# A change to a kernel

A Trainium2 kernel in raw Bass. Each change is traced through the code before it is run; then its result is given, and at the end why.

## The inputs

From the reference program:

~~~python
kernel_name = 'mk_gnn_resnorm_d4_gnn_r64_2d95d7'
~~~

The reference program's inputs, by name, type and shape:

~~~text
x: float32 [100000, 128]
src: int32 [50000]
dst: int32 [50000]
edge_attr_18: float32 [50000, 18]
edge_attr_54: float32 [50000, 54]
edge_weight: float32 [50000]
L0_gnn_W: float32 [256, 128]
L0_gnn_b: float32 [128]
L1_gnn_lin_W: float32 [128, 128]
L1_gnn_lin_b: float32 [128]
L1_gnn_f1_W1: float32 [64, 54]
L1_gnn_f1_W2: float32 [128, 64]
L1_gnn_f2_W1: float32 [64, 18]
L1_gnn_f2_W2: float32 [128, 64]
L1_gnn_conv1_rel_W: float32 [128, 128]
L1_gnn_conv1_rel_b: float32 [128]
L1_gnn_conv1_root_W: float32 [128, 128]
L1_gnn_conv2_rel_W: float32 [128, 128]
L1_gnn_conv2_rel_b: float32 [128]
L1_gnn_conv2_root_W: float32 [128, 128]
L1_gnn_lin1_W: float32 [128, 128]
L1_gnn_lin1_b: float32 [128]
L1_gnn_lin2_W: float32 [128, 128]
L1_gnn_lin2_b: float32 [128]
L1_gnn_cat_W: float32 [128, 256]
L1_gnn_cat_b: float32 [128]
L1_gnn_norm_w: float32 [128]
L1_gnn_norm_b: float32 [128]
L1_gnn_norm_ms: float32 [128]
L1_gnn_lins_W: float32 [3, 128, 128]
L1_gnn_lins_b: float32 [3, 128]
L1_gnn_final_W: float32 [128, 128]
L1_gnn_final_b: float32 [128]
L2_gnn_W: float32 [128, 128]
L2_gnn_b: float32 [128]
L3_gnn_W: float32 [128, 128]
L3_gnn_b: float32 [128]
L3_gnn_gamma: float32 [128]
L3_gnn_beta: float32 [128]
~~~

## The kernel

This version passes the check below. Parts that the changes do not touch are left out, as marked.

~~~python
import concourse.bass as bass
from concourse import mybir
from contextlib import ExitStack
F32 = mybir.dt.float32
BF16 = mybir.dt.bfloat16
I32 = mybir.dt.int32
ALU = mybir.AluOpType
ACT = mybir.ActivationFunctionType
P = 128
H = 128
G = 4
BLK = G * P
# ... lines 13 to 21 left out
DMA = 16
# ... lines 23 to 28 left out
    def sem(name):
        held.append(nc.alloc_semaphore(name=f"{phase}_{name}"))
        return held[-1]
    ctx.callback(clear)
    return sem
class Turn:
    def __init__(self, q, slot, unroll):
        self.q, self.slot, self.unroll = q, slot, unroll
    @property
    def b(self):
        return self.q * self.unroll + self.slot
# ... lines 40 to 42 left out
    def of(self, ring):
        return self.slot % ring
    def round(self, ring):
        return self.q * (self.unroll // ring) + self.slot // ring
    def back(self, lag):
        k = self.slot - lag
        return Turn(self.q + k // self.unroll, k % self.unroll, self.unroll)
    def pair(self):
        return Turn(self.q, self.slot // 2, self.unroll // 2)
    def twice(self, i):
        return Turn(self.q, 2 * self.slot + i, 2 * self.unroll)
    def live(self, n):
        return not self.fixed or 0 <= self.b < n
    def past(self, n):
        return not self.fixed or self.b >= n
# ... lines 58 to 65 left out
def after(eng, sem, count, most=None):
    if isinstance(count, int):
        count = count if most is None else min(count, most)
        if count <= 0:
            return
    eng.wait_ge(sem, count)
def landed(ring, i, parts=1):
    turns = i // ring if isinstance(i, int) else i.round(ring)
    return (turns + 1) * (DMA * parts)
def live(i, n):
    return 0 <= i < n
# ... lines 77 to 85 left out
def turn_squares(nc, out, rows):
    return nc.vector.transpose(out, rows.rearrange("p j (c k) -> p c j k", c=4))
def store_squares(sp, table, turned, sem):
    sp.dma_start(table, turned).then_inc(sem, DMA)
def load_squares(sp, turned, table, sem):
# ... lines 91 to 96 stand in the diff
    return bank[:, :, :].rearrange("p j f -> p (j f)")
def to4(row):
    return row[:, :].unsqueeze(1).broadcast_to([P, G, H])
# ... lines 100 to 131 left out
def transpose4(nc, bank, rows, ident):
    for j in range(G):
        i = nc.tensor.transpose(bank[:, j, :], rows[:, j, :], ident[:, :])
    return i
def split_row(nc, s, row3, part, rest, then):
    then(nc.vector.tensor_copy(part[:, :], rest[:, 0, :]))
    then(nc.vector.tensor_tensor(rest[:, 1, :], rest[:, 0, :], part[:, :], ALU.subtract))
    then(nc.vector.tensor_scalar(row3, part[:, :], s["ident"][0:3, 0:1], None, ALU.mult))
    then(nc.vector.tensor_copy(part[:, :], rest[:, 1, :]))
    then(nc.vector.tensor_tensor(rest[:, 0, :], rest[:, 1, :], part[:, :], ALU.subtract))
    then(nc.vector.scalar_tensor_tensor(row3, part[:, :], s["ident"][0:3, 1:2], row3, ALU.mult, ALU.add))
    then(nc.vector.scalar_tensor_tensor(row3, rest[:, 0, :], s["ident"][0:3, 2:3], row3, ALU.mult, ALU.add))
def build(nc, a, out, n_nodes):
    NB = a["x"].shape[0] // BLK
# ... lines 146 to 160 left out
    with ExitStack() as top:
        def sb(name, shape, dt=F32):
            return top.enter_context(nc.sbuf_tensor(name, shape, dt))
        s = dict(
# ... lines 165 to 168 left out
            ident=sb("ident", [P, P]), eps=sb("eps", [P, 2]), ones=sb("ones", [1, P]), half=sb("minus_half", [P, 32]),
            w0=sb("w0", [P, 2, H]), wsum=sb("w0_sum", [P, H]), wneg=sb("w0_neg", [P, H]), b0=sb("b0_row", [P, H]),
            lin=sb("lin", [P, H]), A1=sb("A1", [P, H]), R1=sb("R1", [P, H]), A2=sb("A2", [P, H]), R2=sb("R2", [P, H]),
# ... lines 172 to 207 left out
def setup(nc, a, tab, s, first, arrivals, ring, EB, NB):
    with ExitStack() as ctx:
        def sb(name, shape, dt=F32):
            return ctx.enter_context(nc.sbuf_tensor(name, shape, dt))
        sem = phase_semaphores(nc, ctx, "setup")
# ... lines 213 to 255 left out
        loads = [(s["w0"][:, :, :], a["L0_gnn_W"].rearrange("(s k) o -> k s o", s=2)),
                 (s["lin"][:, :], a["lin_T"]), (s["cat"][:, :, :], a["cat_T"].rearrange("(s k) o -> k s o", s=2)),
# ... lines 258 to 323 left out
        def _(pool):
            nc.gpsimd.memset(f2w1[:, :], 0.0).then_inc(pads_cleared, 1)
            nc.gpsimd.memset(s["ident"][:, :], 0.0).then_inc(consts, 1)
# ... lines 327 to 331 left out
            nc.gpsimd.affine_select(out=s["ident"][:, :], in_=s["ident"][:, :], compare_op=ALU.not_equal, fill=1.0,
# ... lines 333 to 343 left out
        def _(pe):
            pe.wait_ge(masks, 5)
            pe.wait_ge(consts, 6)
            nc.tensor.matmul(ps_k[:, 0, :], pre[:, W - 1:W], s["ident"][:, :], start=True, stop=True)
            nc.tensor.matmul(ps_k[:, 1, :], cntA[:, W - 1:W], s["ident"][:, :], start=True, stop=True).then_inc(linked, 1)
# ... lines 349 to 362 left out
            for c in range(4):
                i = nc.tensor.transpose(ps_d[:, c, :], cnt_t[:, c, :], s["ident"][0:KC, 0:KC])
# ... lines 365 to 420 left out
def nodes01(nc, a, tab, s, first, arrivals, ring, to_edges1, NB, EB):
    with ExitStack() as ctx:
        def sb(name, shape, dt=F32):
            return ctx.enter_context(nc.sbuf_tensor(name, shape, dt))
        def ps(name):
            return ctx.enter_context(nc.psum_tensor(name, [P, G, P], F32))
        sem = phase_semaphores(nc, ctx, "nodes01", sum(arrivals.values(), []))
        def col(c):
# ... lines 429 to 435 stand in the diff
        run, xdT = sb("p_run", [P, 2, BLK]), sb("p_xdT", [P, 2, BLK])
        ve, oe, oeT = sb("p_ve", [P, 2, G, H]), sb("p_oe", [P, 2, G, H]), sb("p_oeT", [P, 2, BLK])
        C = 3 * G
# ... lines 439 to 441 left out
        bank_t, bank_o, bank_l, bank_u, bank_h, bank_r, bank_s, bank_e = (ps(f"p_ps{i}") for i in range(8))
        x_in, xs_in, xd_in, pen_in = (arrivals[m] for m in ("x_in", "xs_in", "xd_in", "pen_in"))
        saved = [sem(f"saved{i}") for i in range(2)]
        default_chain, b2_split, b2_copied, sdeg_split, sdeg_stored = (
# ... lines 446 to 454 stand in the diff
        s_turned, xd_turned, xd_copied, scanned, e_product, e_biased, e_summed, e_applied, mapped = (
            sem(m) for m in ("s_turned", "xd_turned", "xd_copied", "scanned", "e_product", "e_biased", "e_summed",
                             "e_applied", "mapped"))
# ... lines 458 to 464 stand in the diff
            return lo, C if q.back(1).live(EB) else 2 * G
        block = ctx.enter_context(nc.Block())
        @block.sync
        def _(sp):
            def slots(n):
                return slice(n % 4, n % 4 + 2)
            for t in range(0, NB + 12, 2):
                m = t // 2
                if 4 <= t < NB:
                    after(sp, summed, t - 2)
# ... lines 475 to 481 left out
                if live(n, NB):
                    sp.wait_ge(applied, n + 2)
# ... lines 484 to 497 left out
                        if b % 2 == 0:
                            load_row_pair(sp, ring["cont"][:, b:b + 2, :], tab["cont"], b // 2, to_edges1["cont_in"][b // 2])
                if t == NB + 2:
# ... lines 501 to 511 stand in the diff
                        for k in range(3):
                            sp.dma_start(s["b2x36"][9 * j + 3 * k:9 * j + 3 * k + 3, j, :],
                                         s["b2x3"][:, 0, :]).then_inc(b2_copied, DMA)
# ... lines 515 to 526 left out
        def _(pool):
# ... lines 528 to 552 left out
            for t in range(QB + 1):
                if t == QB:
                    pool.wait_ge(mapped, DMA * G * EB)
                    homes(0)
                    homes(1)
                e = t
                if live(e, EB):
                    map_rows(e, range(0, 2))
                    after(pool, r_added[0], 2 * e - 5)
                    after(pool, s_turned, e - 1)
                    if e >= 1:
                        rows_spaced(xs[:, e % 2], s["src"][:, e * G:(e + 1) * G], xs_in[e % 2])
                    map_rows(e, range(2, G))
                q = Turn(0, t - 1, 1 << 16)
                if q.live(QB):
                    lo, hi = batch(q)
                    pool.wait_ge(guarded, q.b + 1)
                    after(pool, applied, 2 * (q.b - 1), NB)
                    after(pool, e_applied, q.b - 2)
                    nc.gpsimd.tensor_tensor(rs[:, q.of(2), lo:hi], guard[:, q.of(2), lo:hi], s["half"][:, lo:hi],
                                            ALU.pow).then_inc(rooted, 1)
# ... lines 574 to 584 left out
        @block.tensor
        def _(pe):
            def bank_t_left(t):
# ... lines 588 to 595 stand in the diff
                e = t.pair().back(1)
                even = t.slot % 2 == 0
                if t.live(NB):
# ... lines 599 to 611 stand in the diff
                                     start=True, stop=True).then_inc(u_done1, 1)
                    after(pe, h2_ready, n.b)
                    nc.tensor.matmul(flat(bank_u), s["R2"][:, :], xx[:, n.of(4), :],
                                     start=True, stop=True).then_inc(u_done2, 1)
                if t.live(NB):
                    pe.wait_ge(x_copied, t.b + 1)
                    after(pe, biased, t.b)
                    for j in range(G):
# ... lines 620 to 638 stand in the diff
                    transpose4(nc, bank_s, xs[:, e.of(2)], s["ident"]).then_inc(s_turned, 1)
                if not even and e.live(EB):
                    pe.wait_ge(scanned, e.b + 1)
                    pe.wait_ge(xd_copied, e.b + 1)
                    after(pe, e_biased, e.b)
                    for j in range(G):
                        nc.tensor.matmul(bank_e[:, j, :], xdT[:, e.of(2), tile(j)], s["wsum"][:, :], start=True, stop=False)
# ... lines 646 to 652 stand in the diff
                    after(pe, r0_ready, n.b)
                    nc.tensor.matmul(flat(bank_h), s["cat"][:, 0, :], h1[:, n.of(2), :], start=True, stop=False)
                    nc.tensor.matmul(flat(bank_h), s["cat"][:, 1, :], h2[:, n.of(2), :],
# ... lines 656 to 678 stand in the diff
        def _(act):
            def residual(i, n):
                act.wait_ge(r_done[i], n.b + 1)
                after(act, r_added[i], n.b)
                nc.scalar.activation(act_out[i][:, :], flat(bank_r), ACT.Silu, bias=col(LS0 + i)).then_inc(r_act[i], 1)
            def step(t):
                even = t.slot % 2 == 0
                if t.live(NB):
# ... lines 687 to 717 stand in the diff
                if even and e.live(EB):
                    act.wait_ge(xd_turned, e.b + 1)
                    after(act, e_product, e.b - 1)
                    nc.scalar.activation(xdT[:, e.of(2), :], flat(bank_t), ACT.Copy).then_inc(xd_copied, 1)
                q = t.pair().back(1)
                e = q.back(1)
                if even == (t.fixed and t.b >= NB) and e.live(EB):
                    act.wait_ge(scaled, q.b + 1)
                    if e.past(2):
                        act.wait_ge(e_saved[e.of(2)], landed(2, e.back(2)))
# ... lines 728 to 737 stand in the diff
                    nc.scalar.activation(xx[:, n.of(4), :], flat(bank_l), ACT.Silu, bias=col(LIN_B)).then_inc(active, 1)
            staggered(act, FIRST, NB, STEPS, UNROLL, step)
        @block.vector
        def _(dve):
            def residual(i, n):
                dve.wait_ge(r_act[i], n.b + 1)
                if i < 2:
                    after(dve, r_done[i + 1], n.b - 1)
                    after(dve, r_added[i + 1], n.b - 1)
                elif n.past(4):
                    dve.wait_ge(h_saved[n.pair().of(2)], landed(2, n.pair().back(2)))
                nc.vector.tensor_tensor(hs[i + 1][:, n.of(4 if i == 2 else 2), :], act_out[i][:, :], hs[i][:, n.of(2), :],
                                        ALU.add).then_inc(r_added[i], 1)
# ... lines 751 to 760 stand in the diff
                if n.live(NB):
                    c = n.slot % 2 * G
                    dve.wait_ge(product, n.b + 1)
                    after(dve, applied, n.b - 3)
                    nc.vector.tensor_tensor(v[:, n.of(4)], bank_o[:, :, :], to4(s["b0"]), ALU.add).then_inc(biased, 1)
                    dve.wait_ge(biased, n.b + 1)
                    dve.wait_ge(x_in[q.of(2)], landed(2, q))
                    nc.vector.scalar_tensor_tensor(v[:, n.of(4)], v[:, n.of(4)], 0.0, x[:, n.of(4)],
                                                   ALU.max, ALU.add).then_inc(summed, 1)
                q = t.pair().back(1)
                if even and q.live(QB):
                    lo, hi = batch(q)
                    dve.wait_ge(rooted, q.b + 1)
                    after(dve, applied, 2 * (q.b - 1), NB)
                    after(dve, e_applied, q.b - 2)
                    nc.vector.scalar_tensor_tensor(nm[:, q.of(2), lo:hi], st[:, q.of(2), lo:hi, MEAN_OF], -1.0,
                                                   rs[:, q.of(2), lo:hi], ALU.mult, ALU.mult).then_inc(scaled, 1)
                n, q = t, t.pair()
                if n.live(NB):
                    c = n.slot % 2 * G
# ... lines 781 to 787 stand in the diff
                if even and n.live(EB):
                    dve.wait_ge(e_applied, n.b + 1)
                    if n.past(2):
                        dve.wait_ge(squares_saved[n.of(2)], landed(2, n.back(2)))
                    turn_squares(nc, oeT[:, n.of(2), :], oe[:, n.of(2)]).then_inc(e_squared, 1)
                if even and e.live(EB):
                    dve.wait_ge(s_turned, e.b + 1)
                    dve.wait_ge(pen_in[e.of(2)], landed(2, e))
                    after(dve, scanned, e.b)
                    after(dve, e_product, e.b - 1)
                    nc.vector.tensor_tensor_scan(run[:, e.of(2), :], pen[:, e.of(2), :], flat(bank_s),
                                                 initial=run[:, 1 - e.of(2), BLK - 1:BLK] if e.past(1) else 0.0,
                                                 op0=ALU.add, op1=ALU.min).then_inc(scanned, 1)
                if not even and e.live(EB):
# ... lines 802 to 808 stand in the diff
                    after(dve, r_added[0], n.b - 1)
                    nc.vector.scalar_tensor_tensor(hs[0][:, n.of(2), :], flat(bank_h), col(CAT_B), xx[:, n.of(4), :],
                                                   ALU.add, ALU.add).then_inc(r0_ready, 1)
                q = t.pair()
                if not even and e.live(EB):
                    dve.wait_ge(e_biased, e.b + 1)
                    dve.wait_ge(xd_in[e.of(2)], landed(2, e, G))
# ... lines 816 to 818 left out
                    after(dve, scaled, q.b - 1)
                    stats_of(nc, st[:, q.of(2), 2 * G:C], ve[:, e.of(2)]).then_inc(counted, 1)
                if not even and q.live(QB):
                    lo, hi = batch(q)
                    dve.wait_ge(counted, 3 * q.b + 2 if q.live(EB) else 3 * EB)
                    after(dve, rooted, q.b - 1)
                    nc.vector.tensor_scalar(guard[:, q.of(2), lo:hi], st[:, q.of(2), lo:hi, SQUARES], 1.0 / H, LN_EPS,
                                            ALU.mult, ALU.add).then_inc(guarded, 1)
# ... lines 827 to 873 left out
            staggered(dve, FIRST, NB, STEPS, UNROLL, step_and_more)
def edges1(nc, a, tab, s, ring, to_edges1, h_saved, NB, EB, LAST):
    with ExitStack() as ctx:
        def sb(name, shape, dt=F32):
            return ctx.enter_context(nc.sbuf_tensor(name, shape, dt))
        def ps(name):
            return ctx.enter_context(nc.psum_tensor(name, [P, G, P], F32))
        sem = phase_semaphores(nc, ctx, "edges1", sum(to_edges1.values(), []))
# ... lines 882 to 886 left out
        xT, xs, xx = sb("q_xT", [P, 2, BLK]), sb("q_xs", [P, 2, BLK]), sb("q_xx", [P, 2, BLK])
# ... lines 888 to 901 left out
        bank_t, bank_l, bank_f1, bank_f2, bank_u1, bank_u2, bank_h, bank_r = (ps(f"q_ps{i}") for i in range(8))
# ... lines 903 to 906 left out
        (turned, copied, lined_g, lined_o, active_g, active_o, f_ready, mul1, mul2, scanned1, scanned2, u_done1, u_done2,
         h1_ready, h2_ready, cat_done, r0_ready, masked, e_counted, n_masked, n_counted) = (sem(m) for m in (
             "turned", "copied", "lined_g", "lined_o", "active_g", "active_o", "f_ready", "mul1", "mul2", "scanned1",
# ... lines 910 to 913 left out
        r_done, r_act, r_added = ([sem(f"{m}{i}") for i in range(3)] for m in ("r_done", "r_act", "r_added"))
        MASK_AT, DENSE_AT, DENSE_LAG = 5, 8, 1
        STEPS = EB + 3
# ... lines 917 to 928 left out
        def _(sp):
# ... lines 930 to 933 left out
            for t in range(EB + 10):
# ... lines 935 to 964 left out
                if live(e, EB):
                    sp.wait_ge(r_added[2], e + 1)
                    sp.dma_start(tab["eT"][e], hs[3][:, e % 4, :]).then_inc(h_saved[e % 4], DMA)
        @block.gpsimd
        def _(pool):
# ... lines 970 to 975 left out
            for t in range(EB + 2):
# ... lines 977 to 981 left out
                if e >= 2 and live(e, EB):
                    pool.wait_ge(homes_in[e % 4], landed(4, e, G))
                    if e >= 4:
                        pool.wait_ge(turned, turned_before(e - 4) + 1)
# ... lines 986 to 1001 left out
        def _(pe):
            def step(t):
                before = turned_before(t)
                if t.live(EB):
                    pe.wait_ge(rows_in[t.of(4)], landed(4, t, G))
                    after(pe, copied, before)
                    transpose4(nc, bank_t, rows[:, t.of(4)], s["ident"]).then_inc(turned, 1)
# ... lines 1009 to 1015 left out
                if n.live(EB):
                    pe.wait_ge(active_o, n.b + 1)
                    after(pe, h1_ready, n.b)
                    nc.tensor.matmul(flat(bank_u1), s["R1"][:, :], xx[:, n.of(2), :], start=True, stop=False)
# ... lines 1020 to 1022 left out
                if t.live(EB):
                    pe.wait_ge(copied, before + 1)
                    after(pe, active_o, t.b)
                    nc.tensor.matmul(flat(bank_l), s["lin"][:, :], xT[:, t.of(2), :],
                                     start=True, stop=True).then_inc(lined_g, 1)
                n = t.back(2)
                if n.live(EB):
                    pe.wait_ge(r_added[0], n.b + 1)
# ... lines 1031 to 1033 left out
                if n.live(EB):
                    after(pe, h2_ready, n.b)
                    nc.tensor.matmul(flat(bank_u2), s["R2"][:, :], xx[:, n.of(2), :], start=True, stop=False)
# ... lines 1037 to 1039 left out
                if t.live(EB):
                    pe.wait_ge(ea_in[t.of(4)], landed(4, t, 2))
# ... lines 1042 to 1056 left out
                if n.live(EB):
                    pe.wait_ge(r_added[1], n.b + 1)
                    nc.tensor.matmul(flat(bank_r), s["lins"][:, 2, :], hs[2][:, n.of(2), :],
                                     start=True, stop=True).then_inc(r_done[2], 1)
                if t.live(EB):
                    pe.wait_ge(own_in[t.of(4)], landed(4, t, 4))
                    pe.wait_ge(active_g, t.b + 1)
                    nc.tensor.matmul(flat(bank_l), s["lin"][:, :], by_row(flat(own[:, t.of(4)])),
                                     start=True, stop=True).then_inc(lined_o, 1)
                if t.fixed and t.b == MASK_AT:
                    pe.wait_ge(compared, NC + 1)
                    for half, chunks in enumerate((range(0, 4), range(4, 7))):
# ... lines 1069 to 1073 left out
                        i.then_inc(turned, 1)
            staggered(pe, FIRST, LOOP_TO, STEPS, UNROLL, step)
        @block.scalar
        def _(act):
# ... lines 1078 to 1081 left out
            def step(t):
                before = turned_before(t)
                if t.live(EB):
                    act.wait_ge(turned, before + 1)
                    after(act, lined_g, t.b - 1)
                    nc.scalar.activation(xT[:, t.of(2), :], flat(bank_t), ACT.Copy).then_inc(copied, 1)
# ... lines 1088 to 1095 left out
                if t.live(EB):
                    act.wait_ge(lined_g, t.b + 1)
                    after(act, mul2, t.b - 1)
                    nc.scalar.activation(xs[:, t.of(2), :], flat(bank_l), ACT.Silu, bias=col(LIN_B)).then_inc(active_g, 1)
# ... lines 1100 to 1109 left out
                if t.live(EB):
                    act.wait_ge(lined_o, t.b + 1)
                    after(act, r0_ready, t.b - 1)
                    nc.scalar.activation(xx[:, t.of(2), :], flat(bank_l), ACT.Silu, bias=col(LIN_B)).then_inc(active_o, 1)
                if t.fixed and t.b == MASK_AT:
                    act.wait_ge(turned, before + 2)
                    nc.scalar.activation(mask16[:, 0:4, :], bank_t[0:MC, 0:4, :], ACT.Copy).then_inc(copied, 1)
                    act.wait_ge(turned, before + 3)
                    nc.scalar.activation(mask16[:, 4:7, :], bank_t[0:MC, 0:3, :], ACT.Copy).then_inc(copied, 1)
            staggered(act, FIRST, LOOP_TO, STEPS, UNROLL, step)
        @block.vector
        def _(dve):
            def residual(i, n):
# ... lines 1123 to 1129 left out
                elif n.past(4):
                    dve.wait_ge(h_saved[n.of(4)], landed(4, n.back(4)))
                    after(dve, masked, n.b - 3)
                nc.vector.tensor_tensor(hs[i + 1][:, n.of(4 if i == 2 else 2), :], act_out[i][:, :], hs[i][:, n.of(2), :],
                                        ALU.add).then_inc(r_added[i], 1)
            def mask_pair(m):
                for n in (m.twice(0), m.twice(1)):
                    dve.wait_ge(hn_in[m.of(2)], landed(2, m))
                    dve.wait_ge(nmask_in[m.of(2)], landed(2, m))
# ... lines 1139 to 1163 left out
            def step(t):
# ... lines 1165 to 1171 left out
                if n.live(EB):
                    dve.wait_ge(r_added[2], n.b + 1)
                    dve.wait_ge(ends_in[n.pair().of(2)], landed(2, n.pair()))
# ... lines 1175 to 1209 left out
                if t.live(EB):
                    dve.wait_ge(cont_in[t.pair().of(2)], landed(2, t.pair()))
# ... lines 1212 to 1237 left out
def nodes23(nc, tab, s, ring, to_edges2, h_saved, NB, EB, LAST):
    with ExitStack() as ctx:
        def sb(name, shape, dt=F32):
            return ctx.enter_context(nc.sbuf_tensor(name, shape, dt))
        def ps(name):
            return [ctx.enter_context(nc.psum_tensor(f"{name}{i}", [P, G, P], F32)) for i in range(2)]
        sem = phase_semaphores(nc, ctx, "nodes23", h_saved)
# ... lines 1245 to 1261 left out
        bank_n, bank_t, bank_o = ps("r_ps_n"), ps("r_ps_t"), ps("r_ps_o")
# ... lines 1263 to 1323 left out
        def _(pool):
            nc.gpsimd.memset(guard[:, :, :], 1.0).then_inc(cleared, 1)
            nc.gpsimd.memset(zeros3[:, :], 0.0).then_inc(cleared, 1)
            for t in range(TAIL):
                u = t - 1
                if live(u, EB):
# ... lines 1330 to 1332 left out
                    for n in (2 * u, 2 * u + 1):
                        i, c = item(n), n % 2 * G
                        if u >= 3:
                            pool.wait_ge(y_saved[u % 3], landed(3, u - 3))
# ... lines 1337 to 1340 left out
                    if u >= 3:
                        pool.wait_ge(ye_saved[u % 3], landed(3, u - 3))
# ... lines 1343 to 1361 left out
        def _(pe):
            pe.wait_ge(shifted, 1)
            nc.tensor.matmul(bank_row[:, :], tv3[:, :], s["fin"][:, :], start=True, stop=True).then_inc(row_product, 1)
            def norm(i):
                pe.wait_ge((he_in if i % 3 == 2 else h_in)[i // 3 % 2], landed(2, i // 3))
# ... lines 1367 to 1381 left out
            def layer2_turn(n):
                pe.wait_ge(y_ready, item(n) + 1)
                after(pe, copied, n - 1)
                transpose4(nc, bank_t[n % 2], y[:, item(n) % 9], s["ident"]).then_inc(turned, 1)
            def layer2(n):
# ... lines 1387 to 1393 left out
                i_mm.then_inc(product, 1)
# ... lines 1395 to 1411 left out
        def _(act):
            act.wait_ge(chain, 5)
            nc.scalar.activation(c1(SD), c1(V2), ACT.Sqrt, bias=s["eps"][:, 0:1]).then_inc(std_done, 1)
            def square(t, c):
                i = 3 * t + c // G
                act.wait_ge(summed, i + 1)
# ... lines 1418 to 1423 left out
            def layer2_copy(n):
                act.wait_ge(turned, n + 1)
                after(act, product, n - 3)
                nc.scalar.activation(yT[:, n % 4, :], flat(bank_t[n % 2]), ACT.Copy).then_inc(copied, 1)
            def layer2_apply(n):
                u, c = n // 2, n % 2 * G
                act.wait_ge(scaled2, u + 1)
                if n >= 4:
                    act.wait_ge(x3_saved[u % 2], landed(2, u - 2))
# ... lines 1433 to 1435 left out
            for t in range(ROUNDS + 1):
                u1, u3 = t - 1, t - 3
                if 1 <= t:
                    act.wait_ge(guarded, t)
                    after(act, inverted, t - 2)
                    nc.scalar.activation(sd[:, (t - 1) % 2, :], guard[:, (t - 1) % 2, :], ACT.Sqrt).then_inc(rooted, 1)
# ... lines 1442 to 1454 left out
        def _(dve):
# ... lines 1456 to 1481 left out
            def sum_up(i):
                dve.wait_ge(normed, i + 1)
                dve.wait_ge((xe_in if i % 3 == 2 else x_in)[i // 3 % 2], landed(2, i // 3))
                after(dve, y_ready, i - 5)
                nc.vector.tensor_tensor(v[:, i % 6], bank_n[i % 2][:, :, :], x[:, i % 6], ALU.add).then_inc(summed, 1)
            def layer2(n):
                u, c = n // 2, n % 2 * G
                dve.wait_ge(product, n + 1)
# ... lines 1490 to 1513 left out
            for t in range(ROUNDS + 1):
# ... lines 1515 to 1518 left out
                if 1 <= t:
                    dve.wait_ge(rooted, t)
# ... lines 1521 to 1541 left out
                if t < EB:
                    dve.wait_ge(summed, 3 * t + 3)
                    after(dve, guarded, t - 1)
                    stats_of(nc, st[:, k, 0:G], v[:, (3 * t + 2) % 6]).then_inc(e_counted, 1)
                if t < ROUNDS:
# ... lines 1547 to 1557 left out
                    i.then_inc(guarded, 1)
                if t >= TAIL:
                    layer3_tail(t)
def default_half(nc, dve, x3, rs3, u, at, x3_in, o_ready, defaulted, s):
    m = u.pair()
    dve.wait_ge(x3_in[m.of(4)], landed(4, m))
# ... lines 1564 to 1567 left out
def default_half_out(nc, act, o, x3, rs3, u, o_saved, defaulted, o_ready, s):
    m = u.pair()
    act.wait_ge(defaulted, u.b + 1)
    if m.past(4):
        act.wait_ge(o_saved[m.of(4)], landed(4, m.back(4)))
# ... lines 1573 to 1577 left out
def edges2(nc, tab, s, ring, to_edges2, out, NB, EB):
    with ExitStack() as ctx:
        def sb(name, shape, dt=F32):
            return ctx.enter_context(nc.sbuf_tensor(name, shape, dt))
        def ps(name):
            return [ctx.enter_context(nc.psum_tensor(f"{name}{i}", [P, G, P], F32)) for i in range(4)]
        sem = phase_semaphores(nc, ctx, "edges2", sum(to_edges2.values(), []))
        RING, UNROLL, FIRST, LOOP_TO = 8, 8, 16, EB // 8 * 8
        TO_SCAN, TO_PRODUCT, TO_GROW, TO_SUM, TO_ROOT, TO_APPLY, TO_STORE = 2, 3, 3, 4, 5, 6, 9
        TO_DEFAULT = 1
        STEPS = EB + TO_APPLY
# ... lines 1589 to 1599 left out
        (added, turned, scanned, picked, product, grown, summed, counted, guarded, rooted, inverted,
         scaled, applied) = (sem(m) for m in (
# ... lines 1602 to 1610 left out
        def _(sp):
            def pair(tile, m):
                return tile[:, m % 4].rearrange("p (h j) f -> p h (j f)", h=2)
            for m in range(4):
                sp.dma_start(pair(x3, m), x3_v[m]).then_inc(x3_in[m], DMA)
            for t in range(EB + TO_STORE):
# ... lines 1617 to 1627 left out
                if t % 2 == 0 and 4 <= m < EB // 2:
                    after(sp, default_ready, 2 * (m - 4) + 2)
                    sp.dma_start(pair(x3, m), x3_v[m]).then_inc(x3_in[m % 4], DMA)
                m = (t - 5) // 2
                if t % 2 == 1 and live(m, EB // 2):
                    sp.wait_ge(default_ready, 2 * m + 2)
                    sp.dma_start(default_v[m], pair(default_o, m)).then_inc(default_saved[m % 4], DMA)
                e = t - TO_STORE
                if live(e, EB):
                    sp.wait_ge(applied, e + 1)
# ... lines 1638 to 1647 left out
        def _(pe):
            def step(t):
                e = t.back(TO_PRODUCT)
                if e.live(EB):
                    pe.wait_ge(sdeg_in[e.of(8)], landed(8, e))
# ... lines 1653 to 1659 left out
                    i.then_inc(product, 1)
                if t.live(EB):
                    pe.wait_ge(added, t.b + 1)
                    after(pe, scanned, t.b - 3)
                    transpose4(nc, bank_s[t.of(4)], both[:, t.of(4)], s["ident"]).then_inc(turned, 1)
            staggered(pe, FIRST, LOOP_TO, EB + TO_PRODUCT, UNROLL, step)
        @block.scalar
        def _(act):
            def step(t):
                e = t.back(TO_ROOT)
                if e.live(EB):
                    act.wait_ge(guarded, e.b + 1)
                    after(act, inverted, e.b - 3)
                    nc.scalar.activation(sd[:, e.of(4), :], guard[:, e.of(4), :], ACT.Sqrt).then_inc(rooted, 1)
                e = t.back(TO_GROW)
                if e.live(EB):
                    act.wait_ge(own_in[e.of(8)], landed(8, e))
# ... lines 1677 to 1683 left out
                if e.live(EB):
                    act.wait_ge(scaled, e.b + 1)
                    if e.past(4):
                        act.wait_ge(saved[e.of(4)], landed(4, e.back(4)))
                    scale_shift(nc, o[:, e.of(4)], v[:, e.of(4)], rs[:, e.of(4), :], nm[:, e.of(4), :]).then_inc(applied, 1)
# ... lines 1689 to 1693 left out
        def _(dve):
            def step(t):
                if t.live(EB):
                    dve.wait_ge(rows_in[t.of(RING)], landed(RING, t, G))
                    dve.wait_ge(own_in[t.of(8)], landed(8, t))
# ... lines 1699 to 1703 left out
                if e.live(EB):
                    dve.wait_ge(rooted, e.b + 1)
# ... lines 1706 to 1708 left out
                if e.live(EB):
                    dve.wait_ge(turned, e.b + 1)
                    dve.wait_ge(cont_in[e.of(8)], landed(8, e))
# ... lines 1712 to 1717 left out
                if e.live(EB):
                    dve.wait_ge(inverted, e.b + 1)
                    nc.vector.scalar_tensor_tensor(nm[:, e.of(4), :], st[:, e.of(4), :, MEAN_OF], -1.0, rs[:, e.of(4), :],
                                                   ALU.mult, ALU.mult).then_inc(scaled, 1)
                e = t.back(TO_SUM)
                if e.live(EB):
                    dve.wait_ge(product, e.b + 1)
                    dve.wait_ge(grown, e.b + 1)
                    after(dve, applied, e.b - 3)
                    nc.vector.scalar_tensor_tensor(v[:, e.of(4)], bank_o[e.of(4)][:, :, :], 0.0, od[:, e.of(4)],
                                                   ALU.max, ALU.add).then_inc(summed, 1)
                    dve.wait_ge(summed, e.b + 1)
                    after(dve, guarded, e.b - 3)
                    after(dve, scaled, e.b - 3)
                    stats_of(nc, st[:, e.of(4)], v[:, e.of(4)]).then_inc(counted, 1)
                    dve.wait_ge(counted, e.b + 1)
                    after(dve, rooted, e.b - 3)
                    nc.vector.scalar_tensor_tensor(guard[:, e.of(4), :], st[:, e.of(4), :, SQUARES], 1.0 / H,
                                                   s["epsdeg"][:, bass.ds(e.b * G, G)],
                                                   ALU.mult, ALU.add).then_inc(guarded, 1)
# ... lines 1738 to 1753 left out
def edges3(nc, tab, s, out, NB, EB, LAST):
    with ExitStack() as ctx:
        def sb(name, shape, dt=F32):
            return ctx.enter_context(nc.sbuf_tensor(name, shape, dt))
        def ps(name):
            return [ctx.enter_context(nc.psum_tensor(f"{name}{i}", [P, G, P], F32)) for i in range(4)]
        sem = phase_semaphores(nc, ctx, "edges3")
# ... lines 1761 to 1764 left out
        TO_SUM, TO_OUT, TO_SCATTER = TO_NORM + 1, TO_NORM + 2, TO_NORM + 5
        FILL_TO, DRAIN, DRAIN_TO = TO_NORM - 4, TO_NORM + 20, (TO_NORM + EB) // 8 * 8 - 8
        STEPS = EB + TO_OUT + 1
# ... lines 1768 to 1779 left out
        (weighed, turned, scanned, product, y_copied, defaulted, o_ready, countedA, rootedA, invertedA, scaledA, appliedA,
         gained, moved, summed, countedB, rootedB, invertedB, scaledB, appliedB) = (sem(m) for m in (
# ... lines 1782 to 1791 left out
        def _(sp):
            def pair(tile, m):
                return tile[:, m % 4].rearrange("p (h j) f -> p h (j f)", h=2)
            for m in range(4):
                sp.dma_start(pair(x3, m), x3_v[DONE + m]).then_inc(x3_in[m], DMA)
            for t in range(-2, EB + TO_SUM):
# ... lines 1798 to 1802 left out
                if t % 2 == 1 and 4 <= m < NP - DONE:
                    sp.wait_ge(o_ready, 2 * (m - 4) + 2)
                    sp.dma_start(pair(x3, m), x3_v[DONE + m]).then_inc(x3_in[m % 4], DMA)
                m = (t + 1) // 2
                if t % 2 == 1 and live(m, NP - DONE):
                    sp.wait_ge(o_ready, 2 * m + 2)
                    if DONE + m == NP - 1:
                        sp.dma_start(o_last, pair(o, m)[0:LAST // (2 * G)]).then_inc(o_saved[m % 4], DMA)
                    else:
                        sp.dma_start(o_v[DONE + m], pair(o, m)).then_inc(o_saved[m % 4], DMA)
# ... lines 1813 to 1817 left out
                if live(e, EB):
                    after(sp, appliedA, e - 3)
                    sp.wait_ge(y_saved[e % 4], landed(4, e))
# ... lines 1821 to 1841 left out
        def _(pe):
            def step(t):
                e = t.back(TO_PRODUCT)
                if e.live(EB):
# ... lines 1846 to 1852 left out
                    i.then_inc(product, 1)
                if t.live(EB):
                    pe.wait_ge(weighed, t.b + 1)
                    after(pe, scanned, t.b - 3)
                    transpose4(nc, bank_s[t.of(4)], weighted[:, t.of(4)], s["ident"]).then_inc(turned, 1)
# ... lines 1858 to 2000 left out
~~~

## The check

Each version is built for the chip and then run in the instruction-level simulator with its race detector on. The run must end, and the outputs must be finite and agree with the reference within bounds. A version can fail by a data race, a semaphore race, a deadlock, NaN or inf, wrong values, a read of memory that it has not written, or a refusal by the build. The simulator fills memory that was never written with NaN and refuses most reads of bytes that still belong to an earlier tile. The race detector takes semaphore waits and drains, with what follows from them, as order. Queue order serves between TensorE's matmuls and transposes, except in the row-tile case below; on another engine it does not order a compute instruction's write after an earlier compute instruction's read, whatever the distance. It also counts as data races, when nothing orders them, two engines on one PSUM bank and 32-partition quadrant, reads included; two matmuls from different row tiles of one tiling mode into one bank and quadrant; and two Pool instructions in which different Q7 cores both read or both write the same 16 partitions, the cores being counted from each operand's start partition. A wait on an engine's compute instruction covers its earlier compute instructions. Most reads of SBUF or PSUM bytes last written under another tensor's name are refused, padding included.

## Change 1, to the kernel above

~~~diff
--- before.py
+++ after.py
@@ -91,6 +91,12 @@
     for c in range(4):
         sp.dma_start(turned[32 * c:32 * (c + 1)].rearrange("k (r f) -> k r f", r=4),
                      table.rearrange("(r k) (c f) -> c k r f", r=4, c=4)[c]).then_inc(sem, DMA)
+def swap_groups(sp, across, turned, sem):
+    for a in range(4):
+        for c in range(4):
+            sp.dma_start(across[32 * c:32 * (c + 1), a], turned[32 * a:32 * (a + 1), c]).then_inc(sem, DMA)
+def by_column(across):
+    return across.rearrange("p a (j i) -> p j a i", j=G)
 def by_row(turned):
     return turned.rearrange("p (r j i) -> p j r i", r=4, j=G)
 def flat(bank):
@@ -429,7 +435,8 @@
             return s["cols"][:, c:c + 1]
         x, xs, xd, pen = first["x"], first["xs"], first["xd"], first["pen"]
         v, o = sb("p_v", [P, 4, G, H]), sb("p_o", [P, 4, G, H])
-        xT, x1T, xx = sb("p_xT", [P, 2, BLK]), sb("p_x1T", [P, 2, BLK]), sb("p_xx", [P, 4, BLK])
+        xT, xx = sb("p_xT", [P, 2, BLK]), sb("p_xx", [P, 4, BLK])
+        o_turned, x1T = sb("p_oT", [P, 2, 4, 2, P]), sb("p_x1T", [P, 2, 4, 2, P])
         h1, h2 = sb("p_h1", [P, 2, BLK]), sb("p_h2", [P, 2, BLK])
         hs = [sb(f"p_r{i}", [P, 2, BLK]) for i in range(3)] + [ring["own"][:, 4:8].rearrange("p r j f -> p r (j f)")]
         act_out = [sb(f"p_s{i}", [P, BLK]) for i in range(3)]
@@ -446,9 +453,10 @@
             sem(m) for m in ("default_chain", "b2_split", "b2_copied", "sdeg_split", "sdeg_stored"))
         h_saved, e_saved = to_edges1["hT_saved"], [sem(f"e_saved{i}") for i in range(2)]
         squares_saved, e_squared = [sem(f"squares_saved{i}") for i in range(2)], sem("e_squared")
-        (x_turned, x_copied, x1_turned, x1_copied, product, biased, summed, counted, guarded, rooted, scaled,
+        o_squared, x1_in = sem("o_squared"), [sem(f"x1_in{i}") for i in range(2)]
+        (x_turned, x_copied, product, biased, summed, counted, guarded, rooted, scaled,
          applied, lined, active, u_done1, u_done2, h1_ready, h2_ready, cat_done, r0_ready) = (sem(m) for m in (
-             "x_turned", "x_copied", "x1_turned", "x1_copied", "product", "biased", "summed", "counted",
+             "x_turned", "x_copied", "product", "biased", "summed", "counted",
              "guarded", "rooted", "scaled", "applied", "lined", "active", "u_done1", "u_done2", "h1_ready", "h2_ready",
              "cat_done", "r0_ready"))
         r_done, r_act, r_added = ([sem(f"{m}{i}") for i in range(3)] for m in ("r_done", "r_act", "r_added"))
@@ -458,7 +466,7 @@
         x_v, o_v = pair_rows_of(a["x"]), pair_rows_of(tab["t1"][0:NB * BLK, :])
         e_v = rows_of(tab["t1"][NB * BLK:, :])
         QB = EB + 1
-        STEPS = 2 * QB + 4
+        STEPS = NB + 10
         UNROLL, FIRST, LATE = 4, 16, 6
         def batch(q):
             lo = 0 if q.live(EB) else 2 * G
@@ -501,11 +509,17 @@
                     for b in range(4):
                         sp.wait_ge(squares_saved[b % 2], DMA * (b // 2 + 1))
                         load_squares(sp, flat(ring["rows"][:, 4 + b]), tab["t1T"][b], to_edges1["own_in"][b])
-                n = t - 10
+                n = t - 12
                 if live(n, NB):
                     sp.wait_ge(r_added[2], n + 2)
                     sp.dma_start(tab["hT"][n // 2].rearrange("p (h c) -> p h c", h=2),
                                  hs[3][:, slots(n), :]).then_inc(h_saved[n // 2 % 2], DMA)
+                n = t - 6
+                if live(n, NB):
+                    q = n // 2
+                    sp.wait_ge(o_squared, n + 2)
+                    after(sp, lined, n - 2)
+                    swap_groups(sp, x1T[:, q % 2], o_turned[:, q % 2], x1_in[q % 2])
                 if t == LATE + 12:
                     sp.wait_ge(b2_split, 1)
                     for j in range(G):
@@ -588,8 +602,6 @@
                 e = t.back(1).pair().back(1)
                 if t.slot % 2 == 1 and e.live(EB):
                     pe.wait_ge(xd_copied, e.b + 1)
-                elif t.back(4).live(NB):
-                    pe.wait_ge(x1_copied, t.back(4).b + 1)
                 elif t.back(1).live(NB):
                     pe.wait_ge(x_copied, t.b)
             def step(t):
@@ -599,13 +611,13 @@
                     pe.wait_ge(x_in[t.pair().of(2)], landed(2, t.pair()))
                     bank_t_left(t)
                     transpose4(nc, bank_t, x[:, t.of(4)], s["ident"]).then_inc(x_turned, 1)
-                n = t.back(5)
+                n = t.back(8)
                 if n.live(NB):
                     pe.wait_ge(r0_ready, n.b + 1)
                     after(pe, r_act[2], n.b)
                     nc.tensor.matmul(flat(bank_r), s["lins"][:, 0, :], hs[0][:, n.of(2), :],
                                      start=True, stop=True).then_inc(r_done[0], 1)
-                n = t.back(4)
+                n = t.back(7)
                 if n.live(NB):
                     pe.wait_ge(active, n.b + 1)
                     nc.tensor.matmul(flat(bank_l), s["R1"][:, :], xx[:, n.of(4), :],
@@ -620,19 +632,11 @@
                         i = nc.tensor.matmul(bank_o[:, j, :], xT[:, t.of(2), tile(j)], s["w0"][:, 0, :],
                                              start=True, stop=True)
                     i.then_inc(product, 1)
-                n = t.back(5)
+                n = t.back(8)
                 if n.live(NB):
                     pe.wait_ge(r_added[0], n.b + 1)
                     nc.tensor.matmul(flat(bank_r), s["lins"][:, 1, :], hs[1][:, n.of(2), :],
                                      start=True, stop=True).then_inc(r_done[1], 1)
-                n = t.back(3)
-                if n.live(NB):
-                    pe.wait_ge(applied, n.b + 1)
-                    if t.live(NB):
-                        pe.wait_ge(x_copied, t.b + 1)
-                    else:
-                        bank_t_left(t)
-                    transpose4(nc, bank_t, o[:, n.of(4)], s["ident"]).then_inc(x1_turned, 1)
                 if even and e.live(EB):
                     pe.wait_ge(xs_in[e.of(2)], landed(2, e, G))
                     after(pe, scanned, e.b)
@@ -646,7 +650,7 @@
                         i = nc.tensor.matmul(bank_e[:, j, :], run[:, e.of(2), tile(j)], s["wneg"][:, :],
                                              start=False, stop=True)
                     i.then_inc(e_product, 1)
-                n = t.back(4)
+                n = t.back(7)
                 if n.live(NB):
                     pe.wait_ge(h1_ready, n.b + 1)
                     pe.wait_ge(h2_ready, n.b + 1)
@@ -656,23 +660,19 @@
                                      start=False, stop=True).then_inc(cat_done, 1)
                 if even and e.live(EB):
                     pe.wait_ge(xd_in[e.of(2)], landed(2, e, G))
-                    if t.back(3).live(NB):
-                        pe.wait_ge(x1_copied, t.back(3).b + 1)
-                    elif t.live(NB):
-                        pe.wait_ge(x_copied, t.b + 1)
-                    else:
-                        bank_t_left(t)
+                    after(pe, x_copied, t.b + 1, NB)
                     transpose4(nc, bank_t, xd[:, e.of(2)], s["ident"]).then_inc(xd_turned, 1)
-                n = t.back(5)
+                n = t.back(8)
                 if n.live(NB):
                     pe.wait_ge(r_added[1], n.b + 1)
                     nc.tensor.matmul(flat(bank_r), s["lins"][:, 2, :], hs[2][:, n.of(2), :],
                                      start=True, stop=True).then_inc(r_done[2], 1)
-                n = t.back(3)
+                n = t.back(6)
                 if n.live(NB):
-                    pe.wait_ge(x1_copied, n.b + 1)
+                    q = n.pair()
+                    pe.wait_ge(x1_in[q.of(2)], landed(2, q, 16))
                     after(pe, h1_ready, n.b)
-                    nc.tensor.matmul(flat(bank_l), s["lin"][:, :], x1T[:, n.of(2), :],
+                    nc.tensor.matmul(flat(bank_l), s["lin"][:, :], by_column(x1T[:, q.of(2), :, n.slot % 2]),
                                      start=True, stop=True).then_inc(lined, 1)
             staggered(pe, FIRST, NB, STEPS, UNROLL, step)
         @block.scalar
@@ -687,31 +687,26 @@
                     act.wait_ge(x_turned, t.b + 1)
                     after(act, product, t.b - 1)
                     nc.scalar.activation(xT[:, t.of(2), :], flat(bank_t), ACT.Copy).then_inc(x_copied, 1)
-                n = t.back(5)
+                n = t.back(8)
                 if n.live(NB):
                     residual(0, n)
-                n = t.back(4)
+                n = t.back(7)
                 if n.live(NB):
                     act.wait_ge(u_done1, n.b + 1)
                     after(act, cat_done, n.b - 1)
                     nc.scalar.activation(h1[:, n.of(2), :], flat(bank_l), ACT.Silu, bias=col(B1)).then_inc(h1_ready, 1)
                     act.wait_ge(u_done2, n.b + 1)
                     nc.scalar.activation(h2[:, n.of(2), :], flat(bank_u), ACT.Silu, bias=col(B2)).then_inc(h2_ready, 1)
-                n = t.back(5)
+                n = t.back(8)
                 if n.live(NB):
                     residual(1, n)
-                n = t.back(3)
-                if n.live(NB):
-                    act.wait_ge(x1_turned, n.b + 1)
-                    after(act, lined, n.b - 1)
-                    nc.scalar.activation(x1T[:, n.of(2), :], flat(bank_t), ACT.Copy).then_inc(x1_copied, 1)
                 n = t.back(2)
                 if n.live(NB):
                     q, c = n.pair(), n.slot % 2 * G
                     act.wait_ge(scaled, q.b + 1)
                     if n.past(4):
                         act.wait_ge(saved[q.of(2)], landed(2, q.back(2)))
-                        act.wait_ge(x1_turned, n.b - 3)
+                        act.wait_ge(o_squared, n.b - 3)
                     scale_shift(nc, o[:, n.of(4)], v[:, n.of(4)], rs[:, q.of(2), c:c + G],
                                 nm[:, q.of(2), c:c + G]).then_inc(applied, 1)
                 e = t.pair().back(1)
@@ -728,10 +723,10 @@
                         act.wait_ge(e_squared, e.b - 1)
                     scale_shift(nc, oe[:, e.of(2)], ve[:, e.of(2)], rs[:, q.of(2), 2 * G:C],
                                 nm[:, q.of(2), 2 * G:C]).then_inc(e_applied, 1)
-                n = t.back(5)
+                n = t.back(8)
                 if n.live(NB):
                     residual(2, n)
-                n = t.back(3)
+                n = t.back(6)
                 if n.live(NB):
                     act.wait_ge(lined, n.b + 1)
                     after(act, r0_ready, n.b - 3)
@@ -751,10 +746,18 @@
             def step(t):
                 even = t.slot % 2 == 0
                 e = t.pair().back(1)
-                n = t.back(6)
+                n = t.back(9)
                 if n.live(NB):
                     residual(2, n)
-                n = t.back(5)
+                n = t.back(3)
+                if n.live(NB):
+                    q = n.pair()
+                    dve.wait_ge(applied, n.b + 1)
+                    if n.past(4):
+                        dve.wait_ge(x1_in[q.of(2)], landed(2, q.back(2), 16))
+                    turn_squares(nc, o_turned[:, q.of(2), :, n.slot % 2].rearrange("p c (j i) -> p c j i", j=G),
+                                 o[:, n.of(4)]).then_inc(o_squared, 1)
+                n = t.back(8)
                 if n.live(NB):
                     residual(0, n)
                 n, q = t, t.pair()
@@ -781,7 +784,7 @@
                     dve.wait_ge(summed, n.b + 1)
                     after(dve, scaled, q.b - 1)
                     stats_of(nc, st[:, q.of(2), c:c + G], v[:, n.of(4)]).then_inc(counted, 1)
-                n = t.back(5)
+                n = t.back(8)
                 if n.live(NB):
                     residual(1, n)
                 n = t.pair().back(3)
@@ -802,7 +805,7 @@
                     dve.wait_ge(e_product, e.b + 1)
                     after(dve, e_applied, e.b - 1)
                     nc.vector.tensor_tensor(ve[:, e.of(2)], bank_e[:, :, :], to4(s["b0"]), ALU.add).then_inc(e_biased, 1)
-                n = t.back(4)
+                n = t.back(7)
                 if n.live(NB):
                     dve.wait_ge(cat_done, n.b + 1)
                     after(dve, r_done[0], n.b - 1)
~~~

### Trace

1. Hunks in order.
   - The helpers `swap_groups` (16 DMAs, each +16) and `by_column` are added.
   - `x1T` becomes [P,2,4,2,P] and `o_turned` is new; each is 8 KiB per partition.
   - `x1_turned` and `x1_copied` go; `o_squared` and `x1_in[2]` come. `STEPS` becomes `NB + 10`.
   - Sync: the hT store moves from t-10 to t-12, and a swap is issued at n = t-6.
   - PE: `bank_t_left` loses its x1 branch, and the o transpose into `bank_t` goes. Lags 3, 4, 5 become 6, 7, 8, and `lined` reads `by_column`.
   - ACT: the x1T copy goes, the same lags move, and `o` reuse waits on `o_squared`.
   - DVE: residual lags move from 5 to 8 (and 6 to 9 for residual 2), the `cat_done` lag from 4 to 7, and a 32x32 turn of `o` is added at lag 3.
   - The gpsimd block is not in the diff.

2. Layout. Does the two-stage transpose give features by rows? The DVE transpose works in 32x32 blocks (the Trainium skill, VectorE), so `o_turned[32a+k, c, h, 32j+i] = o[32a+i, j, 32c+k]`. `swap_groups` writes `across[32c+k, a] = turned[32a+k, c]`, which carries (h, 32j+i) along. `by_column` reads in the order j, a, i, which is column 128j+32a+i. That is the old x1T. Each DMA run is 2*128*4 = 1024 contiguous bytes on 32 partitions, with partitions in dim 0 on both sides.

3. `x1_in` counts. A pair gets 16 DMAs of 16 = 256, and `landed(2, q, 16)` = (q//2+1)*256. Can pair q+2 fill the count early? Its swap needs `o_squared` of its own nodes, and that turn first does `dve.wait_ge(x1_in[q.of(2)], landed(2, q.back(2), 16))`. So no two pairs are in flight on one semaphore. The same wait guards the overwrite of `o_turned`.

4. Overwrite of `x1T`: the swap for n = 2q does `after(sp, lined, n - 2)`, so nodes n-4 and n-3 have been read. Overwrite of `o`: ACT waits `o_squared, n.b - 3`, so node n-4 has been turned. Both are ordered.

5. `bank_t` without x1. At an odd t the preceding user is xd of step t-1, and `xd_copied, e.b + 1` is awaited. At an even t it is x of t-1, and `x_copied, t.b` is awaited. The xd transpose does `after(pe, x_copied, t.b + 1, NB)`. The last xd falls at t = NB (NB = 2*EB, which matches the final `counted` value `3 * EB`), after x of NB-1. The removed waits leave no gap here.

6. Step count. The last residual 2 is node NB-1 at t = NB+8, below NB+10. The last hT store is n = NB-2 at t = NB+10, inside `range(0, NB + 12, 2)`. Nothing is dropped.

7. Progress across engines. Which unchanged code waits on semaphores whose producers moved three steps later? `r_added[0]` has such a waiter on the Pool queue: `after(pool, r_added[0], 2 * e - 5)`, in iteration e, ahead of `rows_spaced`. Count 2e-5 means that node 2e-6 has finished residual 0.

8. Before the change, DVE ran residual 0 of node 2e-6 at step 2e-6+5 = 2e-1. Now `n = t.back(8)` puts it at step 2e-6+8 = 2e+2.

9. What does Pool owe DVE behind that wait? In the same iteration t = e, later in program order, `q = Turn(0, t - 1, 1 << 16)` computes `rs` for q = e-1 and does `.then_inc(rooted, 1)`. DVE, at the even step t with `q = t.pair().back(1)`, does `dve.wait_ge(rooted, q.b + 1)`. For q = e-1 that is step 2e.

10. Numbers.
   - e = 0, 1, 2: 2e-5 is -5, -3, -1. `after` returns without waiting, so Pool can produce `rooted` 1 (in iteration 1) and 2 (in iteration 2).
   - e = 3: Pool waits for `r_added[0] >= 1`, which is node 0. DVE issues that at step 8.
   - DVE step 6: q = 3-1 = 2 is live, so DVE waits for `rooted >= 3`. Only Pool iteration 3 raises it, after the wait above.
   - DVE is an in-order queue. It cannot reach step 8 while waiting in step 6. Pool cannot pass iteration 3.

11. Could something else raise `r_added[0]`? Its printed increment is in the DVE `residual(i, n)` with i = 0, called only at `n = t.back(8)`. In steps 0 to 6 that n is negative, and `live` is false for fixed turns; steps below FIRST = 16 take that form. Could Pool skip the wait? Its guard is `live(e, EB)`, true at e = 3, since FIRST = 16 fixed steps with NB = 2*EB put EB well above 3. In the old lags, node 0 came at DVE step 5, before step 6, which is why the cycle was absent.

12. Remaining places. DVE's turn at step t needs `applied` of node t-3, given at ACT step t-1, whose `scaled` comes at DVE step t-1 or earlier. PE at step t waits for the swap issued in sync iteration t or t-1, whose `o_squared` needs DVE step t-2 at the latest. The sync lines 475 to 481 and 484 to 497 are not printed. SBUF grows by 12 KiB per partition and the total cannot be formed. The matmul's moving operand has three free dims, the form `by_row` also gives.

13. Forecast. Layout, buffer reuse and semaphore counts hold on the printed lines. The wait cycle Pool iteration 3 → `r_added[0]` from DVE step 8 → DVE step 6 → `rooted` 3 from Pool iteration 3 is closed on every schedule and falls in the first few steps. The run should stop there with the engines waiting on each other.

Verdict before the run: it deadlocks (chance of passing: 3 in 100).

### Result

The version deadlocked.

~~~text
DeadlockException: Deadlock detected!
simulate(): machine quiescent with 21 timeline(s) still parked — deadlock:
  Core 0: DVE waits for PL, PL waits for DVE.
  The program has branches, so an instruction said to be still to come may never run.
  Core 0: DVE is stuck at I-9228 (EventSemaphore, just before kernel.py:779): nodes01_rooted (Sem181) is 2 and must be >= 3. PL I-3396 (TensorTensor, kernel.py:586) would add 1, but comes 14 instructions after I-3375, where PL is stuck; 96 more instructions would add to it.
  Core 0: PL is stuck at I-3375 (EventSemaphore, just before kernel.py:556): nodes01_r_added0 (Sem198) is 0 and must be >= 1. DVE I-9292 (TensorTensor, kernel.py:744) would add 1, but comes 41 instructions after I-9228, where DVE is stuck; 19 more instructions would add to it.
  Core 0: ACT is stuck at I-8492 (EventSemaphore, just before kernel.py:1
~~~

## Trying a fix

Steps 7 to 10 found this: PL at I-3375 needs `nodes01_r_added0` 1, DVE at I-9228 needs `nodes01_rooted` 3, and each stands behind the other. The repair must lower Pool's count by the three added lags: DVE step 2e-1 now finishes node 2e-9, count 2e-8.

~~~diff
--- before.py
+++ after.py
@@ -573,5 +573,5 @@
                 if live(e, EB):
                     map_rows(e, range(0, 2))
-                    after(pool, r_added[0], 2 * e - 5)
+                    after(pool, r_added[0], 2 * e - 8)
                     after(pool, s_turned, e - 1)
                     if e >= 1:
~~~

Pool iteration e again needs DVE step 2e-1 at most, before DVE step 2e waits for its `rooted`. Iterations 3 and 4 lose this wait, but `s_turned` still guards `xs`, and `guarded` limits how far Pool runs ahead. The later swap and store waits look back to earlier DVE steps. The remaining risks are a lag tied to these semaphores in a left-out line and a fault in the squares or tail that the deadlock hid. Chance of passing: 77 in 100.

The patched version passed the check.

The run confirms that lowering Pool's count by three removes the cycle, and that no race or wrong value follows in the simulator; the patched version was not run on a chip. The patch cures the fault and keeps the whole change. It gives up the wait at e = 3 and 4, where the count is now -2 and 0, and from e = 5 on it asks for three nodes fewer. What that wait was for is not visible in the printed lines, so only the passed check shows that the lower count is enough. The word "must" above is too strong: with a count of 2e-7 Pool would need node 2e-8, whose residual 0 stands in DVE step 2e ahead of the `rooted` wait, so a reduction by two already breaks this cycle. Three restores the old distance of one step.

## Why change 1 failed

The rule comes from the code: two in-order queues deadlock when each waits for an increment that lies behind the other's wait. Before the change the old lag put node 2e-6 one DVE step ahead of the `rooted` wait that Pool iteration e serves. A chip would hang too: the Trainium skill's page on hangs lists unsatisfiable semaphore waits as a usual cause.

The trace in hindsight. The forecast was right, with the right cause. Steps 7 to 10 decided it, and they hold. Step 11 rested on unprinted parts: the body of `staggered` and the size of EB. The result settles both as far as needed, since Pool did park on that wait. Step 12 left the SBUF total open; the failing version was built and simulated, so space did not refuse it. The layout and reuse findings of steps 2 to 6 are consistent with the pass of the patched version, which carries the same lines.

To carry over. When a software-pipelined stage is moved to a later step, search every other engine's queue, including blocks the diff leaves alone, for waits on that stage's semaphores. Recompute at which step each count is reached, against what that queue owes the producer behind the wait.
